# A change to a kernel

A Trainium2 kernel in raw Bass. Each change is traced through the code before it is run; then its result is given, and at the end why.

## The inputs

From the reference program:

~~~python
kernel_name = 'mk_xattn_ffn_d1_seqx_r8_7d4d0a'
~~~

The reference program's inputs, by name, type and shape:

~~~text
x: float32 [32, 128, 128]
ctx_1024: float32 [32, 128, 128]
L0_xattn_W_qkv: float32 [128, 3072]
L0_xattn_W_out: float32 [1024, 128]
L0_xattn_b_out: float32 [128]
L0_ffn_Wg: float32 [16, 128]
L0_ffn_bg: float32 [16]
L0_ffn_Wgu: float32 [16, 128, 256]
L0_ffn_bgu: float32 [16, 256]
L0_ffn_Wd: float32 [16, 128, 128]
L0_ffn_bd: float32 [16, 128]
~~~

## The kernel

This version passes the check below. Parts that the changes do not touch are left out, as marked.

~~~python
from contextlib import ExitStack
import concourse.bass as bass
from concourse import mybir
F32 = mybir.dt.float32
F16 = mybir.dt.float16
I32 = mybir.dt.int32
U32 = mybir.dt.uint32
ALU = mybir.AluOpType
ACT = mybir.ActivationFunctionType
AX = mybir.AxisListType
P = 128
HI, LO = 0, 1
# ... lines 13 to 15 left out
ALPHA = 1.702
LIMIT = 7.0
NOWHERE = 1 << 20
def xattn_moe_kernel(nc, x, ctx, W_qkv, W_out, b_out, Wg, bg, Wgu, bgu, Wd, bd, out):
    NB, S, D = x.shape
    INNER = W_out.shape[0]
    NE = Wg.shape[0]
    DH = 64
    NH = INNER // DH
    PAIRS = NB // 2
    QUADS = NH // 4
    STEPS = 2 * QUADS
    ALLQ = PAIRS * STEPS
    TOK = NB * S
    ROOM = TOK + P
    ROW = P + 2
    BLOCKS = 2 * TOK // P + NE
    BPAIRS = BLOCKS // 2
    WHOLE = 2 * TOK // P // 2
# ... lines 35 to 40 stand in the diff
    results = nc.dram_tensor("results", [2 * TOK, D], F32, kind="Internal").ap()
    magnitudes = nc.dram_tensor("magnitudes", [2, P, 2], F32, kind="Internal").ap()
    bias_gu_rows = nc.dram_tensor("bias_gu_rows", [2, 2, NE * P], F16, kind="Internal").ap()
    bias_d_rows = nc.dram_tensor("bias_d_rows", [2, NE * P], F16, kind="Internal").ap()
    es = ExitStack()
    with es:
        def sb(name, shape, dt=F32):
            return es.enter_context(nc.sbuf_tensor(name, shape, dt))
        def sem(name):
            return es.enter_context(nc.semaphore(name))
        banks = [es.enter_context(nc.psum_tensor(f"bank{i}", [P, 512], F32)) for i in range(8)]
        score_bank = banks[0:2]
        pt_bank, o_bank, qk_bank, misc_bank, ot_bank, out_bank = banks[2:8]
# ... lines 54 to 59 left out
        stage = sb("stage", [P, 4096])
        w_qkv = sb("w_qkv", [P, 2, 3 * INNER], F16)
        w_out = sb("w_out", [P, 2, 8, D], F16)
        w_gu = ctx_sb[:, :, :].rearrange("p b d -> p (b d)").bitcast(F16).rearrange("p (h e n) -> p h e n", h=2, e=NE)
        w_d = sb("w_d", [P, 2, NE, D], F16)
        bias_gu = sb("bias_gu", [P, NE, 256], F16)
        bias_d = sb("bias_d", [P, NE, D], F16)
# ... lines 67 to 78 left out
        scale_from = sb("scale_from", [P, 8])
# ... lines 80 to 82 left out
        ident = sb("ident", [P, P])
        ident16 = sb("ident16", [P, P], F16)
        ones16 = sb("ones16", [P, P], F16)
        before16 = sb("before16", [P, P], F16)
# ... lines 87 to 93 left out
        xT = sb("xT", [P, 2, 2, 512], F16)
        stats = sb("stats", [P, 2, 6])
        mv = sb("mv", [P, 2, 2])
        var_eps = sb("var_eps", [P, 2])
        rstd = sb("rstd", [P, 2])
        shift2 = sb("shift2", [P, 2])
        under2 = sb("under2", [P, 2])
        zeros = sb("zeros", [P, 512])
# ... lines 102 to 109 stand in the diff
        nbias = sb("nbias", [P, 2, 4])
        probs = sb("probs", [P, 2, 4, P])
        pT = sb("pT", [P, 2, 2, 512], F16)
        rsum = sb("rsum", [P, 4])
        o_nat = sb("o_nat", [P, 4, 256])
        oT = sb("oT", [P, 2, 512], F16)
# ... lines 116 to 123 left out
        best_at = sb("best_at", [P, 2, 8], U32)
        egap = sb("egap", [P, 2])
        onehot = sb("onehot", [P, 4, NE])
        chosen16 = sb("chosen16", [P, 2, NE], F16)
        picked = sb("picked", [P, 4, NE])
# ... lines 129 to 142 stand in the diff
        span = hidden[:, :, :, :].rearrange("p k t n -> p (k t n)")
        picks = sb("picks", [P, 8])
        blocks_i = sb("blocks_i", [P, NE], I32)
        table_f = sb("table_f", [P, 4])
        GROUPS = (BLOCKS + 2 + 5) // 6
        experts_row = sb("experts_row", [1, 6 * GROUPS])
        packing = sb("packing", [1, GROUPS])
        expert_groups = sb("expert_groups", [1, GROUPS], I32)
# ... lines 151 to 157 stand in the diff
        score_mm qmax_ok nbias_ok exp_ok pt_mm pt_hi pt_lo pv_mm rsum_ok o_ok ot_mm ot_hi ot_lo out_mm
        x1_ok stat2 stat2_agg rstd2_ok under2_ok shift2_ok y_ok yhalf ylow yT_mm lg_mm rank_mm
        best_ok best_at_ok choice_ok onehot_ok chosen_ok egap_ok
        place_ok next_ok slots_ok denom_ok wgt_ok wgt2_ok row_ok
        table_cols table_mm table_ok cleared
        t_mm t_ok gu_mm gate_ok up_ok sig_ok glu_ok h_ok ht_mm ht_hi ht_lo d_mm z_ok
        sum_ok fin_ok fin_sent""".split()
        s = {n: sem("s_" + n) for n in names}
        block_in = [sem(f"s_block_in{i}") for i in range(NBUF)]
        scattered = [sem(f"s_scattered{i}") for i in range(2)]
        z_sent = [sem(f"s_z_sent{i}") for i in range(NZ)]
# ... lines 169 to 173 left out
        def wait(eng, name, value):
            if not isinstance(value, int) or value > 0:
                eng.wait_ge(s[name], value)
# ... lines 177 to 192 left out
        SPREAD_AFTER = {1: (3, 1), 11: (5, 2)}
# ... lines 194 to 199 left out
        def qk_item(par, t, half):
            which, blk = (t % 4) // 2, 4 * (t // 4) + 2 * (t % 2)
            if which == 0:
                return q_nat[:, par, blk // 2, half, :, :]
            return keys[:, par, half, blk:blk + 2, :]
        def by_two(m):
            return 0 < m // STEPS < PAIRS - 1
        def ends(m):
            return m % 2 == 1 or not by_two(m)
        def columns(m):
            return slice(0, 512) if by_two(m) else slice(m % 2 * 256, m % 2 * 256 + 256)
        def taken(m):
            return sum(ends(k) for k in range(m + 1)) + (not ends(m)) if m >= 0 else 0
# ... lines 213 to 219 stand in the diff
            for q in range(BPAIRS + STAGES):
                body(q, q % NBUF, q // NBUF)
        def tiles(q):
# ... lines 223 to 238 stand in the diff
        d_stage = stage[:, 0:NE * D].rearrange("p (e n) -> p e n", e=NE)
        def d_chunk(p, r):
            return 2 * (p - 2) + r // 4 if 2 <= p < 6 and r in (1, 5) else None
        GU_HIGH = {(15, 1): (0,), (15, 4): (1,), (15, 7): (2,), (16, 3): (3,), (16, 4): (4,), (16, 5): (5,), (17, 3): (6, 7)}
        GU_LOW = {(15, 1): (0,), (15, 4): (1,), (15, 7): (2,), (16, 6): (3, 4), (16, 7): (5,)}
        def gu_part(k):
            half, e4 = k % 2, slice(4 * (k // 2), 4 * (k // 2) + 4)
            return gu_stage[:, half, e4], w_gu[:, HI, e4, half * P:(half + 1) * P], w_gu[:, LO, e4, half * P:(half + 1) * P]
# ... lines 247 to 249 left out
        CHUNKS = TOK // CHUNK
        CLEARED_AFTER = (2, 4, 7, 8, 10, 12, 14)
        sorted_rows = places[0:NE * ROOM, :].rearrange("(e r) w -> e r w", e=NE)
        @block.sync
        def _(sp):
            for c in range(3):
                third = slice(c * INNER, (c + 1) * INNER)
                sp.dma_start(stage[:, third], W_qkv[:, third]).then_inc(in_w[c], 16)
# ... lines 258 to 261 left out
            for h in range(2):
                for c in range(2):
                    for i in range(2):
                        at = 3 * INNER + (2 * h + c) * 256
# ... lines 266 to 271 left out
            def clear(c):
                wait(sp, "cleared", 16 * c)
                if c >= 2:
                    sp.wait_ge(scattered[0], 64 * (c - 1))
                sp.dma_start(sorted_rows[:, c * CHUNK:(c + 1) * CHUNK, :].rearrange("e (p k) w -> p e (k w)", k=DEEP),
                             blank[:, :, :].rearrange("p k w -> p (k w)").unsqueeze(1).to_broadcast([P, NE, DEEP * ROW])
                             ).then_inc(s["cleared"], 16)
            def move_q(q, g):
                sp.wait_ge(s["score_mm"], q * 8 - 2 + 2 * g)
                for t in (4 * g, 4 * g + 1):
# ... lines 282 to 286 left out
                    for odd in range(2):
                        rows = slice(64 * odd, 64 * odd + 64)
# ... lines 289 to 293 left out
            for q in range(1, PAIRS):
                for g in range(2):
                    move_q(q, g)
                if q in SPREAD_AFTER:
                    first, k = SPREAD_AFTER[q]
                    sp.wait_ge(s["absmax"], first + 2)
                    sp.dma_start(magnitudes[k - 1], largest[:, first:first + 2]).then_inc(s["magnitudes_out"], 16)
# ... lines 301 to 311 left out
            sp.dma_start(sorted_rows[:, TOK:ROOM, :].rearrange("e p w -> p e w"),
                         blank[:, 0, :].unsqueeze(1).to_broadcast([P, NE, ROW])).then_inc(s["cleared"], 16)
            sp.wait_ge(s["bias_half"], 3)
            for half in range(2):
                for c in range(2):
                    sp.dma_start(bias_gu_rows[half, c].rearrange("(k f) -> k f", f=16),
                                 bgu_half[:, half, c, :]).then_inc(s["bias_out"], 16)
                sp.dma_start(bias_d_rows[half].rearrange("(k f) -> k f", f=16), bd_half[:, half, :]).then_inc(s["bias_out"], 16)
            sp.wait_ge(s["bias_out"], 16 * 6)
            sp.wait_ge(s["bias_zero"], 2)
            for half in range(2):
                sp.dma_start(bias_gu[half:half + 1].rearrange("o e (c f) -> o e c f", c=2),
                             bias_gu_rows[half:half + 1].rearrange("o c (e f) -> o e c f", e=NE)).then_inc(s["bias_in"], 16)
                sp.dma_start(bias_d[half:half + 1].rearrange("o e f -> o (e f)"), bias_d_rows[half:half + 1]).then_inc(s["bias_in"], 16)
            sp.dma_start(places[NE * ROOM:NE * ROOM + P, :], blank[:, 0, :]).then_inc(s["blank_in"], 16)
            sp.wait_ge(s["cleared"], 16 * (CHUNKS + 1))
            sp.wait_ge(s["blank_in"], 16)
            sp.wait_ge(s["gu_lo"], 6)
            sp.wait_ge(s["table_ok"], 1)
            def load(q, u, i):
                if block_live(q, 0):
                    both = sp.value_load(block_starts[0:1, q:q + 1], min_val=0, max_val=2048 * 2048 - 1)
# ... lines 334 to 347 stand in the diff
            res = results.rearrange("(c p b) d -> c p b d", c=2, p=P)
            for g, (first, n) in enumerate(LAST_GROUPS):
                if g >= 4:
                    sp.wait_ge(s["fin_ok"], g - 3)
                for c in range(2):
                    sp.dma_start(r_in[:, g % 4, c, 0:n], res[c, :, first:first + n]).then_inc(results_in[g % 4], 16)
        @block.scalar
        def _(act):
# ... lines 356 to 362 left out
            act.wait_ge(s["zeroed"], 6)
            nc.scalar.activation(spare[:, :], zeros[:, 0:1], ACT.Copy)
            def scale_ctx(q):
                wait(act, "prep_mm", q)
                nc.scalar.activation(xhat[:, 1, :, :], ctx_sb[:, bass.ds(q * 2, 2), :], ACT.Copy,
                                     scale=scale_to[:, 1:2]).then_inc(s["ctx_ok"], 1)
            act.wait_ge(s["scales"], 1)
            for c in range(2):
                third = slice(c * INNER, (c + 1) * INNER)
                nc.scalar.activation(w_qkv[:, HI, third], stage[:, third], ACT.Copy, scale=scale_to[:, 0:1]).then_inc(s["w_hi"], 1)
                act.wait_ge(s["w_hi"], c + 1)
                nc.scalar.activation(stage[:, third], stage[:, third], ACT.Copy, scale=scale_to[:, 0:1]).then_inc(s["w_scaled"], 1)
            act.wait_ge(s["scales"], 2)
            scale_ctx(0)
            act.wait_ge(s["v_scaled"], 1)
            nc.scalar.activation(w_qkv[:, HI, 2 * INNER:3 * INNER], stage[:, 2 * INNER:3 * INNER], ACT.Copy).then_inc(s["w_hi"], 1)
            act.wait_ge(s["prep_mm"], 1)
            nc.scalar.activation(xT[:, 0, HI, :], misc_bank[:, :], ACT.Copy).then_inc(s["prep_hi"], 1)
# ... lines 381 to 412 left out
            nc.scalar.activation(w_out[:, HI].rearrange("p b n -> p (b n)"), stage[:, 3 * INNER:4096], ACT.Copy,
                                 scale=scale_to[:, 2:3]).then_inc(s["wo_hi"], 1)
            act.wait_ge(s["wo_hi"], 1)
            nc.scalar.activation(stage[:, 3 * INNER:4096], stage[:, 3 * INNER:4096], ACT.Copy,
                                 scale=scale_to[:, 2:3]).then_inc(s["wo_scaled"], 1)
            def weights_high(p, r):
# ... lines 419 to 424 left out
                for k in GU_HIGH.get((p, r), ()):
                    source, high, low = gu_part(k)
                    act.wait_ge(s["scales2"], 2)
                    act.wait_ge(s["ctx_ok"], PAIRS)
                    nc.scalar.activation(high, source, ACT.Copy, scale=scale_to[:, 5:6]).then_inc(s["gu_hi"], 1)
            def steps(p, par):
                for r in range(STEPS):
                    n = p * STEPS + r
                    if live(p, r, 6) and ends(n - 6):
                        wait(act, "ot_mm", n - 5)
                        wait(act, "out_mm", taken(n - 8))
                        at = columns(n - 6)
                        nc.scalar.activation(oT[:, HI, at], ot_bank[:, at], ACT.Copy).then_inc(s["ot_hi"], 1)
                    if live(p, r, 1):
                        b = (r + 1) % 2
                        wait(act, "qmax_ok", n)
                        nc.scalar.activation(nbias[:, b, :], qmax[:, b, :], ACT.Copy, scale=bias_scale).then_inc(s["nbias_ok"], 1)
                        wait(act, "nbias_ok", n)
                        wait(act, "pt_mm", n - 2)
                        for k in range(4):
                            last = nc.scalar.activation(probs[:, b, k, :], score_bank[b][:, k * P:(k + 1) * P],
                                                        ACT.Exp, bias=nbias[:, b, k:k + 1], scale=exp_scale)
                        last.then_inc(s["exp_ok"], 1)
                    if r == (3 if p >= PAIRS else 5) and pair_live(p - 2):
                        wait(act, "best_ok", p * 2 - 2)
                        wait(act, "wgt2_ok", p - 2)
                        for j in range(2):
                            nc.scalar.activation(egap[:, j:j + 1], best[:, j, 0:1], ACT.Exp, bias=best[:, j, 1:2],
                                                 scale=-1.0).then_inc(s["egap_ok"], 1)
                    if live(p, r, 2):
                        wait(act, "pt_mm", n - 1)
                        wait(act, "pv_mm", n - 3)
                        nc.scalar.activation(pT[:, r % 2, HI, :], pt_bank[:, :], ACT.Copy).then_inc(s["pt_hi"], 1)
                    if pair_live(p + 1):
                        copy_qk(p + 1, 1 - par, r)
                    if ORDER[r][0] == "V" and pair_live(p + 1):
# ... lines 461 to 474 stand in the diff
                        wait(act, "yhalf", p * 2 - 2)
                        wait(act, "ylow", p * 2 - 2)
                        for j in range(2):
                            nc.scalar.activation(y[:, j, :], x_sb[:, p * 2 - 2 + j, :], ACT.Identity, bias=shift2[:, j:j + 1],
                                                 scale=rstd2[:, j:j + 1]).then_inc(s["y_ok"], 1)
                    if ORDER[r] == "PREP" and pair_live(p + 2):
                        wait(act, "prep_mm", p + 3)
                        nc.scalar.activation(xT[:, par, HI, :], misc_bank[:, :], ACT.Copy).then_inc(s["prep_hi"], 1)
                    if ORDER[r] == "YT" and pair_live(p - 2):
                        wait(act, "yT_mm", p - 1)
                        nc.scalar.activation(yT[:, :], misc_bank[:, 0:256], ACT.Copy).then_inc(s["misc_free"], 1)
                    if isinstance(p, int):
                        weights_high(p, r)
# ... lines 488 to 523 stand in the diff
                act.dma_start(out[first:first + n].rearrange("b t d -> t b d"), x_sb[:, first:first + n, :]).then_inc(s["fin_sent"], 16)
            act.wait_ge(s["fin_sent"], 16 * len(LAST_GROUPS))
        @block.gpsimd
        def _(pool):
            nc.gpsimd.memset(ident[:, :], 0.0).then_inc(s["zeroed"], 1)
            nc.gpsimd.memset(ident16[:, :], 0.0).then_inc(s["zeroed"], 1)
            nc.gpsimd.memset(ones16[:, :], 1.0).then_inc(s["zeroed"], 1)
            nc.gpsimd.memset(minus_half[:, :], -0.5).then_inc(s["zeroed"], 1)
            nc.gpsimd.memset(ones2[:, :], 1.0).then_inc(s["zeroed"], 1)
            nc.gpsimd.memset(zeros[:, :], 0.0).then_inc(s["zeroed"], 1)
            pool.wait_ge(s["zeroed"], 6)
            for t in (ident, ident16):
                nc.gpsimd.affine_select(out=t[:, :], in_=t[:, :], compare_op=ALU.not_equal, fill=1.0, base=0,
                                        pattern=[[-1, P]], channel_multiplier=1).then_inc(s["consts"], 1)
            nc.gpsimd.affine_select(out=before16[:, :], in_=ones16[:, :], compare_op=ALU.is_gt, fill=0.0, base=0,
                                    pattern=[[1, P]], channel_multiplier=-1).then_inc(s["consts"], 1)
            nc.gpsimd.memset(v[:, :, HI, :, :, DH:VW], 1.0).then_inc(s["ones_v"], 1)
            nc.gpsimd.memset(v[:, :, LO, :, :, DH:VW], 0.0).then_inc(s["ones_v"], 1)
            def inverse_root(ready, count, mean_var, ve, rs, done, adds):
# ... lines 543 to 545 left out
                nc.gpsimd.tensor_tensor(rs[:, :], ve[:, :], minus_half[:, :], ALU.pow).then_inc(s[done], 1)
            def normal_rows(q):
                wait(pool, "rstd_ok", q + 1)
                wait(pool, "prep_mm", q)
                for j in range(2):
                    nc.gpsimd.tensor_scalar(xhat[:, 0, j, :], x_sb[:, q * 2 + j, :], mv[:, j, 0:1], rstd[:, j:j + 1],
                                            ALU.subtract, ALU.mult).then_inc(s["xhat_ok"], 1)
            def row_shift2(q):
                nc.gpsimd.tensor_tensor(under2[:, :], zeros[:, 0:2], mv2[:, :, 0], ALU.subtract).then_inc(s["under2_ok"], 1)
# ... lines 555 to 632 left out
            def steps(p, par):
                adds = adds_before(p)
                for r in range(STEPS):
# ... lines 636 to 644 left out
                    if (p, r) == (0, 4):
                        pool.wait_ge(s["wo_hi"], 1)
                        pool.wait_ge(s["wo_scaled"], 1)
                        nc.gpsimd.tensor_tensor(w_out[:, LO].rearrange("p b n -> p (b n)"), stage[:, 3 * INNER:4096],
                                                w_out[:, HI].rearrange("p b n -> p (b n)"), ALU.subtract).then_inc(s["wo_lo"], 1)
# ... lines 650 to 655 left out
                    if r == 7 and pair_live(p - 1) and p < PAIRS:
                        for j in range(2):
                            wait(pool, "yhalf", p * 2 - 1 + j)
                            nc.gpsimd.tensor_tensor(halves[:, 1 - par, j, :, P:2 * P], y[:, j, :].unsqueeze(1).to_broadcast([P, 2, P]),
                                                    halves[:, 1 - par, j, :, 0:P], ALU.subtract).then_inc(s["ylow"], 1)
                    if r == (3 if p >= PAIRS else 6) and pair_live(p - 2):
                        denominators(p - 2)
                    if r == 4 and p >= PAIRS:
                        finish_rows(p - 2)
                    if (p, r) == (PAIRS + 1, 5):
                        scatter(p - 2, (0, 1))
                    if (p, r) == (PAIRS, 6):
                        scatter(p - 2, (0,), (1,))
                        scatter(p - 2, (1,))
                    if p <= PAIRS and pair_live(p - 3):
                        if r == 0:
                            finish_rows(p - 3)
                        if p == PAIRS and r == 1:
                            scatter(p - 3, (0, 1))
                        elif p < PAIRS and r in (1, 2, 4, 5):
# ... lines 676 to 689 stand in the diff
            count = [0]
            def link(ins):
                count[0] += 1
                ins.then_inc(s["setup"], 1)
# ... lines 694 to 698 left out
            def magnitude(col, ap):
                nc.vector.tensor_reduce(largest[:, col:col + 1], ap, AX.X, ALU.max,
                                        apply_absolute_value=True).then_inc(s["absmax"], 1)
            parts = [0]
            def part_magnitude(ap):
                nc.vector.tensor_reduce(part_largest[:, parts[0]:parts[0] + 1], ap, AX.X, ALU.max,
                                        apply_absolute_value=True).then_inc(s["part_max"], 1)
# ... lines 706 to 713 left out
            def prep_low(q, par, bank=misc_bank):
                wait(dve, "prep_hi", q + 1)
                nc.vector.tensor_tensor(xT[:, par, LO, :], bank[:, :], xT[:, par, HI, :], ALU.subtract).then_inc(s["misc_free"], 1)
            def v_low(q, par, k, bank=misc_bank):
                wait(dve, "v_hi", q * 4 + k + 1)
                heads = slice(8 * (k % 2), 8 * (k % 2) + 8)
                nc.vector.tensor_tensor(v[:, par, LO, k // 2, heads, 0:DH], bank[:, :].rearrange("p (h d) -> p h d", h=8),
                                        v[:, par, HI, k // 2, heads, 0:DH], ALU.subtract).then_inc(s["misc_free"], 1)
            def largest_row(bank, k, at):
                dve.wait_ge(s["largest_mm"], k + 1)
                nc.vector.tensor_reduce(row_max[0:1, :], bank[0:1, at:at + P], AX.X, ALU.max).then_inc(s["row_max_ok"], 1)
# ... lines 725 to 743 left out
            whole, half = both[:, 0:NE], both[:, NE + 1:2 * NE + 1]
# ... lines 745 to 816 left out
            def weights_low(p, r):
# ... lines 818 to 830 left out
                if 7 <= p < 11 and r in (1, 5):
                    dve.wait_ge(s["in_wgu"], 16)
                    at = 2 * (p - 7) + r // 4
# ... lines 834 to 849 left out
            def steps(p, par):
                for r in range(STEPS):
                    n = p * STEPS + r
                    if live(p, r, 6) and ends(n - 6):
                        wait(dve, "ot_hi", taken(n - 6))
                        at = columns(n - 6)
# ... lines 856 to 964 left out
            is_whole, is_half, left, half_key, expert, place, base = (picks[:, k:k + 1] for k in range(7))
# ... lines 966 to 992 left out
            based = place_of(nc.vector.scalar_tensor_tensor(out=base, in0=expert, scalar=float(ROOM // P), in1=base, op0=ALU.mult, op1=ALU.add))
            place_of(nc.vector.tensor_scalar(table_f[:, 0:1], expert, float(NE - 1), None, ALU.min))
            dve.wait_ge(s["setup"], based)
            nc.vector.tensor_scalar(table_f[:, 1:2], place, base, float(NE * ROOM // P), ALU.add, ALU.min).then_inc(s["table_cols"], 1)
            dve.wait_ge(s["table_mm"], 1)
            starts = table_bank[0:1, P:P + BLOCKS].rearrange("o (b t) -> o b t", t=2)
            link(nc.vector.tensor_scalar(first_starts[:, :], starts[:, :, 0], 2.0, None, ALU.mult))
            nc.vector.scalar_tensor_tensor(out=block_starts[:, :], in0=starts[:, :, 1], scalar=4096.0, in1=first_starts[:, :],
                                           op0=ALU.mult, op1=ALU.add).then_inc(s["table_ok"], 1)
            link(nc.vector.memset(experts_row[:, :], 0.0))
            link(nc.vector.tensor_copy(experts_row[:, 2:2 + BLOCKS], table_bank[0:1, 0:BLOCKS]))
            six = experts_row[:, :].rearrange("o (g k) -> o g k", k=6)
            link(nc.vector.tensor_copy(packing[:, :], six[:, :, 5]))
            for k in (4, 3, 2, 1):
                link(nc.vector.scalar_tensor_tensor(out=packing[:, :], in0=packing[:, :], scalar=float(NE), in1=six[:, :, k],
                                                    op0=ALU.mult, op1=ALU.add))
            nc.vector.scalar_tensor_tensor(out=expert_groups[:, :], in0=packing[:, :], scalar=float(NE), in1=six[:, :, 0],
                                           op0=ALU.mult, op1=ALU.add).then_inc(s["table_ok"], 1)
            gate_up_low(6)
# ... lines 1012 to 1042 stand in the diff
                both = r_in[:, g % 4, :, 0:n]
                nc.vector.tensor_tensor(both[:, 0], both[:, 0], both[:, 1], ALU.add).then_inc(s["sum_ok"], 1)
                dve.wait_ge(s["sum_ok"], g + 1)
                rows = x_sb[:, first:first + n, :]
                nc.vector.scalar_tensor_tensor(out=rows, in0=both[:, 0], scalar=scale_from[:, 3:4], in1=rows,
                                               op0=ALU.mult, op1=ALU.add).then_inc(s["fin_ok"], 1)
        @block.tensor
        def _(pe):
            def three(dst, a_hi, a_lo, b_hi, b_lo, start=True, stop=True):
                nc.tensor.matmul(dst, a_hi, b_hi, start=start, stop=False)
                nc.tensor.matmul(dst, a_hi, b_lo, start=False, stop=False)
                return nc.tensor.matmul(dst, a_lo, b_hi, start=False, stop=stop)
            def prep(q, bank=misc_bank):
                wait(pe, "xhat_ok", q * 2 + 2)
                wait(pe, "ctx_ok", q + 1)
                for w in range(2):
                    for j in range(2):
                        last = nc.tensor.transpose(bank[:, (2 * w + j) * P:(2 * w + j + 1) * P], xhat[:, w, j, :], ident[:, :])
                last.then_inc(s["prep_mm"], 1)
            def project_qk(q, par, t, bank=qk_bank):
# ... lines 1063 to 1072 left out
                for i in range(2):
                    col = which * INNER + (blk + i) * P
                    last = three(bank[:, i * 256:i * 256 + 256], w_qkv[:, HI, col:col + P], w_qkv[:, LO, col:col + P],
# ... lines 1076 to 1087 left out
                nc.tensor.transpose(bank[0:1, at:at + P], largest[:, k:k + 1], ident[:, :]).then_inc(s["largest_mm"], 1)
            def spread(bank, k, at):
                pe.wait_ge(s["row_max_ok"], k + 1)
                nc.tensor.matmul(bank[:, at + P:at + P + 1], ones2[0:1, :], row_max[0:1, 0:1], start=True, stop=True).then_inc(s["spread_mm"], 1)
# ... lines 1092 to 1117 left out
            def scores(p, par, r, n):
                j, half, odd = r // 4, (r // 2) % 2, r % 2
                rows, tok = slice(64 * odd, 64 * odd + 64), slice(j * P, j * P + P)
                wait(pe, "exp_ok", n - 1)
                for k in range(4):
# ... lines 1123 to 1129 left out
                    last = three(score_bank[r % 2][:, k * P:(k + 1) * P], a[HI], a[LO], b[HI], b[LO])
                last.then_inc(s["score_mm"], 1)
            def fill(bank, n):
                for k in range(n):
                    nc.tensor.matmul(bank[:, :], ones16[:, :], w_qkv[:, HI, 0:512], start=True, stop=True)
            def steps(p, par):
                for r in range(STEPS):
# ... lines 1137 to 1152 left out
                    if live(p, r, 2):
                        wait(pe, "exp_ok", n - 1)
                        wait(pe, "pt_lo", n - 2)
                        for k in range(4):
                            last = nc.tensor.transpose(pt_bank[:, k * P:(k + 1) * P], probs[:, r % 2, k, :], ident[:, :])
# ... lines 1158 to 1161 left out
                    if pair_live(p + USES[item]):
# ... lines 1163 to 1167 left out
                        elif item == "RANK":
# ... lines 1169 to 1171 left out
                            for at, first in ((NE, before16), (2 * NE, ones16)):
                                nc.tensor.matmul(misc_bank[:, at:at + NE], first[:, :], c1, start=True, stop=False)
                                last = nc.tensor.matmul(misc_bank[:, at:at + NE], ones16[:, :], c0, start=False, stop=True)
# ... lines 1175 to 1177 left out
                        elif item == "YT":
                            wait(pe, "y_ok", p * 2 - 2)
                            for j in range(2):
                                last = nc.tensor.transpose(misc_bank[:, j * P:(j + 1) * P], y[:, j, :], ident[:, :])
                            last.then_inc(s["yT_mm"], 1)
                        else:
                            for j in range(2):
                                last = nc.tensor.matmul(misc_bank[:, j * NE:(j + 1) * NE], yT[:, j * P:(j + 1) * P], wg_T[:, :],
# ... lines 1186 to 1189 left out
                    if live(p, r, 3):
                        vp = par if r >= 3 else 1 - par
                        rr = (r - 3) % STEPS
                        j, half, odd = rr // 4, (rr // 2) % 2, rr % 2
# ... lines 1194 to 1197 left out
                        for k in range(4):
                            head, tok = 8 * half + 2 * k + odd, slice(k * P, k * P + P)
                            last = three(o_bank[:, k * (DH + 1):(k + 1) * (DH + 1)], pT[:, (r + 1) % 2, HI, tok], pT[:, (r + 1) % 2, LO, tok],
                                         v[:, vp, HI, j, head, 0:DH + 1], v[:, vp, LO, j, head, 0:DH + 1])
                        last.then_inc(s["pv_mm"], 1)
                    if live(p, r, 5):
                        wait(pe, "o_ok", n - 4)
                        wait(pe, "ot_lo", taken(n - 6 if ends(n - 6) else n - 7))
                        for k in range(2):
                            at = (n - 5) % 2 * 256 + k * P
                            last = nc.tensor.transpose(ot_bank[:, at:at + P], o_nat[:, (r - 5) % 4, k * P:(k + 1) * P], ident[:, :])
                        last.then_inc(s["ot_mm"], 1)
                    if live(p, r, 6) and ends(n - 6):
# ... lines 1211 to 1213 left out
                        at = columns(n - 6)
                        if at.start // 256 + (n - 6) // 2 * 2 - (n - 6) // 4 * 4 == 0:
                            wait(pe, "x1_ok", (n - 6) // 4)
                        for k in range(at.start // P, at.stop // P):
                            blk = (n - 6) // 2 % 2 * 4 + k
                            last = three(out_bank[:, 0:P], oT[:, HI, k * P:(k + 1) * P], oT[:, LO, k * P:(k + 1) * P],
                                         w_out[:, HI, blk, :], w_out[:, LO, blk, :], start=(blk == 0), stop=(blk == 7))
                        last.then_inc(s["out_mm"], 1)
            over_pairs(pe, steps)
            pe.wait_ge(s["table_cols"], 1)
            for c in range(2):
                to = table_bank[0:1, c * P:c * P + BLOCKS].rearrange("o (g k) -> o g k", k=10)
                for at, where in ((0, slice(0, 8)), (4 * WHOLE // 2, slice(8, 10))):
                    n = where.stop - where.start
                    last = nc.tensor.matmul(to[:, :, where], table_f[:, c:c + 1],
                                            ident[:, at:at + 8 * n].rearrange("p (g k) -> p g k", k=n), start=True, stop=True)
            last.then_inc(s["table_mm"], 1)
            fill(banks[2], 18)
# ... lines 1232 to 1303 stand in the diff
        "L0_ffn_Wgu", "L0_ffn_bgu", "L0_ffn_Wd", "L0_ffn_bd"]
def kernel(**inputs):
    import numpy as _np
    import concourse.bacc as _bacc
    from concourse import mybir as _mybir
# ... lines 1309 to 1311 left out
    for name in _INS:
        a = _np.ascontiguousarray(inputs[name])
        arrays[f"in_{name}_dram"] = a
        args.append(nc.dram_tensor(f"in_{name}_dram", a.shape, _mybir.dt.from_np(a.dtype), kind="ExternalInput").ap())
    shape = inputs["x"].shape
    args.append(nc.dram_tensor("out_0_dram", shape, _mybir.dt.float32, kind="ExternalOutput").ap())
# ... lines 1318 to 1320 left out
~~~

## The check

Each version is built for the chip and then run in the instruction-level simulator with its race detector on. The run must end, and the outputs must be finite and agree with the reference within bounds. A version can fail by a data race, a semaphore race, a deadlock, NaN or inf, wrong values, a read of memory that it has not written, or a refusal by the build. The simulator fills memory that was never written with NaN and refuses most reads of bytes that still belong to an earlier tile. The race detector takes semaphore waits and drains, with what follows from them, as order. Queue order serves between TensorE's matmuls and transposes, except in the row-tile case below; on another engine it does not order a compute instruction's write after an earlier compute instruction's read, whatever the distance. It also counts as data races, when nothing orders them, two engines on one PSUM bank and 32-partition quadrant, reads included; two matmuls from different row tiles of one tiling mode into one bank and quadrant; and two Pool instructions in which different Q7 cores both read or both write the same 16 partitions, the cores being counted from each operand's start partition. A wait on an engine's compute instruction covers its earlier compute instructions. Most reads of SBUF or PSUM bytes last written under another tensor's name are refused, padding included.

## Change 1, to the kernel above

~~~diff
--- before.py
+++ after.py
@@ -35,6 +35,7 @@
     HALF = P // 2
     NBUF = 12
     NZ = 6
+    DEPTH = 4
     VW = DH + 2
     assert S == P and D == P and NE == 16 and STEPS == 8 and BLOCKS == 80
     places = nc.dram_tensor("places", [NE * ROOM + P, ROW], F32, kind="Internal").ap()
@@ -102,8 +103,6 @@
         qkf = sb("qkf", [P, 2, 512])
         q_nat = sb("q_nat", [P, 2, 4, 2, 2, 256], F16)
         q_pad = sb("q_pad", [P, 2, 2, 8, 256], F16)
-        apart = q_pad[:, :, :, :, :].rearrange("p h o b n -> p (h o b n)")[:, 0:7 * 256]
-        bT_apart, hT_apart, ones_apart = apart[:, 0:640], apart[:, 640:1408], apart[:, 1408:1792]
         keys = sb("keys", [P, 2, 2, 8, 256], F16)
         v = sb("v", [P, 2, 2, 2, NH, VW], F16)
         qmax = sb("qmax", [P, 2, 4])
@@ -129,14 +128,16 @@
         slots = sb("slots", [P, 2, 4], U32)
         denom = sb("denom", [P, 2])
         payload = sb("payload", [P, 2, 2, 2, ROW])
-        bT = sb("bT", [P, 2, 2, 2, P], F16)
-        gate = sb("gate", [P, 2, 2, P])
-        up = sb("up", [P, 2, 2, P])
+        tags = sb("tags", [P, NBUF, 2, 2])
+        turned = stage[:, 0:NBUF * 256].bitcast(F16).rearrange("p (b t h n) -> p b t h n", b=NBUF, t=2, h=2)
+        wide = q_nat[:, :, :, :, :, :].rearrange("p a b h i n -> p (a b h i n)").bitcast(F32).rearrange(
+            "p (w k t n) -> p w k t n", w=4, k=DEPTH, t=2)
+        gate, up, sigs, inner = (wide[:, w] for w in range(4))
         sig = sb("sig", [P, 2, 2, P])
         all_largest = sig[:, :, :, :].rearrange("p k t n -> p k (t n)")
         glu = sb("glu", [P, 2, P])
         hidden = sb("hidden", [P, 2, 2, P])
-        hT = sb("hT", [P, 2, 2, 256], F16)
+        hT = keys[:, :, :, :, :].rearrange("p a h b n -> p (a h b n)")[:, 0:DEPTH * 512].rearrange("p (k h n) -> p k h n", k=DEPTH, h=2)
         z = sb("z", [P, NZ, 2, P])
         blank = z[:, :, :, :].rearrange("p a b c -> p (a b c)")[:, 0:4 * ROW].rearrange("p (k w) -> p k w", k=4)
         order = sb("order", [P, 4])
@@ -151,7 +152,7 @@
         block_starts = sb("block_starts", [1, BPAIRS], I32)
         first_starts = sb("first_starts", [1, BPAIRS])
         names = """carrier in_small in_wo in_wd in_wgu
-        zeroed consts apart_ok pad_zero ones_v blank_ok blank_in part_max absmax largest_mm row_max_ok spread_mm scales scales2
+        zeroed consts pad_zero ones_v blank_ok blank_in part_max absmax largest_mm row_max_ok spread_mm scales scales2
         w_hi w_scaled v_scaled w_lo wo_hi wo_scaled wo_lo fac_out d_hi d_lo gu_hi gu_lo magnitudes_out magnitudes_in bias_half bias_zero bias_out bias_in wgT_mm wgT_ok setup
         factors stat stat_agg pool_add rstd_ok xhat_ok ctx_ok x_bias prep_mm prep_hi
         qk_mm qk_copied first_high first_split qk_high act_high act_split qk_split v_mm v_hi misc_free
@@ -213,7 +214,7 @@
         def over_pairs(eng, body):
             for p in range(PAIRS + 2):
                 body(p, p % 2)
-        STAGES = 5
+        STAGES = 6
         def block_live(q, lag):
             return 0 <= q - lag < BPAIRS
         def over_blocks(eng, body):
@@ -223,16 +224,15 @@
             return 1 if q % 5 == 4 else 2
         def sent(q):
             return 16 * sum(tiles(v) for v in range(q % NZ, q + 1, NZ))
-        def rows_apart(half):
-            return hT_apart[:, half * 384:(half + 1) * 384].rearrange("p (t w) -> p t w", t=2)[:, :, 0:HALF]
+        def own(t):
+            return slice(t * HALF, (t + 1) * HALF)
         def wait_sent(eng, q):
             if q >= 0:
                 eng.wait_ge(z_sent[q % NZ], sent(q))
         halves = payload[:, :, :, :, 0:P].bitcast(F16)
-        rows_in = stage[:, 0:NBUF * 2 * ROW].rearrange("p (b t w) -> p b t w", b=NBUF, t=2)
-        rows16 = rows_in[:, :, :, 0:P].bitcast(F16)
-        t_bank = [banks[0][:, :].bitcast(F16), banks[1][:, :].bitcast(F16)]
-        gu_bank, ht_bank, d_bank, table_bank = banks[2:4], banks[4:6], banks[6:8], banks[7]
+        gu_bank, table_bank = banks[0:4], banks[7]
+        ht_part = [banks[4 + k // 2][:, k % 2 * 256:k % 2 * 256 + 256] for k in range(DEPTH)]
+        d_part = [banks[6 + k // 2][:, k % 2 * 256:k % 2 * 256 + 256] for k in range(DEPTH)]
         r_in = ctx_sb[:, 0:NB, :].rearrange("p (u c b) d -> p u c b d", u=4, c=2)
         LAST_GROUPS = [(4 * g, 4) for g in range(NB // 4 - 1)] + [(NB - 4, 2), (NB - 2, 2)]
         gu_stage = stage[:, :].rearrange("p (e f c) -> p c e f", e=NE, c=2)
@@ -334,14 +334,14 @@
                     if q == 0:
                         for par in range(2):
                             sp.wait_ge(scattered[par], 64 * (PAIRS // 2))
-                    if q == NBUF - 1:
-                        sp.wait_ge(s["gu_lo"], 8)
                     wait_sent(sp, q - NBUF)
                     n = P if tiles(q) == 2 else HALF
                     for t, at in enumerate((both % 2048, both // 2048)):
                         place = nc.s_assert_within(at, 0, NE * ROOM // HALF, skip_runtime_bounds_check_because="the table holds no other") * HALF
-                        to = rows_in[:, u, t, :] if tiles(q) == 2 else rows_in[t * HALF:(t + 1) * HALF, u, 0, :]
-                        sp.dma_start(to, places[bass.ds(place, n), :]).then_inc(block_in[u], 16)
+                        to = turned[:, u, t, :, :] if tiles(q) == 2 else turned[:, u, 0, :, own(t)]
+                        sp.dma_start_transpose(to, places[bass.ds(place, n), 0:P].bitcast(F16)).then_inc(block_in[u], 16)
+                        to = tags[:, u, t, :] if tiles(q) == 2 else tags[own(t), u, 0, :]
+                        sp.dma_start(to, places[bass.ds(place, n), P:ROW]).then_inc(block_in[u], 16)
             over_blocks(sp, load)
             for k in range(NZ):
                 sp.wait_ge(z_sent[k], sent(BPAIRS - 1 - (BPAIRS - 1 - k) % NZ))
@@ -461,14 +461,6 @@
                         v_high(p + 1, 1 - par, int(ORDER[r][1]))
                     if r == 1 and pair_live(p + 2):
                         scale_ctx(p + 2)
-                    if (p, r) == (PAIRS, 7):
-                        act.wait_ge(s["score_mm"], ALLQ)
-                        for k in range(2):
-                            nc.scalar.activation(apart[:, k * 896:(k + 1) * 896], zeros[:, :].bitcast(F16)[:, 0:896],
-                                                 ACT.Copy).then_inc(s["apart_ok"], 1)
-                        act.wait_ge(s["apart_ok"], 2)
-                        nc.scalar.activation(ones_apart.rearrange("p (t c) -> p t c", t=2)[:, :, 0:HALF],
-                                             ones16[:, :].rearrange("p (t c) -> p t c", t=2), ACT.Copy).then_inc(s["apart_ok"], 1)
                     if r == 7 and pair_live(p - 1):
                         wait(act, "shift2_ok", p)
                         wait(act, "yT_mm", p - 1)
@@ -488,36 +480,23 @@
             over_pairs(act, steps)
             nc.scalar.activation(spare[:, :], zeros[:, 0:1], ACT.Sigmoid)
             def expert_steps(q, u, i):
-                if block_live(q, 5):
-                    wait(act, "d_mm", q - 4)
-                    wait_sent(act, q - 5 - NZ)
-                    n = tiles(q - 5)
+                if block_live(q, 4):
+                    k, n = (q - 4) % DEPTH, tiles(q - 4) * P
+                    wait(act, "ht_mm", q - 3)
+                    wait(act, "d_mm", q - 7)
+                    nc.scalar.activation(hT[:, k, HI, 0:n], ht_part[k][:, 0:n], ACT.Copy).then_inc(s["ht_hi"], 1)
+                if block_live(q, 1):
+                    k, n = (q - 1) % DEPTH, tiles(q - 1)
+                    wait(act, "gate_ok", q)
+                    wait(act, "glu_ok", q - 4)
+                    nc.scalar.activation(sigs[:, k, 0:n], gate[:, k, 0:n], ACT.Sigmoid, scale=ALPHA).then_inc(s["sig_ok"], 1)
+                if block_live(q, 6):
+                    k, n = (q - 6) % DEPTH, tiles(q - 6)
+                    wait(act, "d_mm", q - 5)
+                    wait_sent(act, q - 6 - NZ)
                     for t in range(n):
-                        nc.scalar.activation(z[:, (q - 5) % NZ, t, :], d_bank[(u + 1) % 2][:, t * P:(t + 1) * P], ACT.Copy,
-                                             scale=rows_in[:, (q - 5) % NBUF, t, P:P + 1]).then_inc(s["z_ok"], 2 // n)
-                if block_live(q, 0):
-                    wait(act, "t_mm", q + 1)
-                    wait(act, "gu_mm", q - 1)
-                    if tiles(q) == 2:
-                        nc.scalar.activation(bT[:, u % 2].rearrange("p a b c -> p (a b c)"), t_bank[u % 2][:, 0:512],
-                                             ACT.Copy).then_inc(s["t_ok"], 1)
-                    else:
-                        to = bT_apart.rearrange("p (t w) -> p t w", t=2)[:, :, 0:256].rearrange("p t (h c) -> p t h c", h=2)
-                        nc.scalar.activation(to[:, :, :, 0:HALF], t_bank[u % 2][:, 0:256].rearrange("p (h t c) -> p t h c", h=2, t=2),
-                                             ACT.Copy).then_inc(s["t_ok"], 1)
-                if block_live(q, 3):
-                    wait(act, "ht_mm", q - 2)
-                    wait(act, "d_mm", q - 4)
-                    if tiles(q - 3) == 2:
-                        nc.scalar.activation(hT[:, (u + 1) % 2, HI, :], ht_bank[(u + 1) % 2][:, 0:256], ACT.Copy).then_inc(s["ht_hi"], 1)
-                    else:
-                        nc.scalar.activation(rows_apart(HI), ht_bank[(u + 1) % 2][:, 0:P].rearrange("p (t c) -> p t c", t=2),
-                                             ACT.Copy).then_inc(s["ht_hi"], 1)
-                if block_live(q, 1):
-                    wait(act, "gate_ok", q)
-                    wait(act, "glu_ok", q - 2)
-                    n = tiles(q - 1)
-                    nc.scalar.activation(sig[:, (u + 1) % 2, 0:n], gate[:, (u + 1) % 2, 0:n], ACT.Sigmoid, scale=ALPHA).then_inc(s["sig_ok"], 1)
+                        nc.scalar.activation(z[:, (q - 6) % NZ, t, :], d_part[k][:, t * P:(t + 1) * P], ACT.Copy,
+                                             scale=tags[:, (q - 6) % NBUF, t, 0:1]).then_inc(s["z_ok"], 2 // n)
             over_blocks(act, expert_steps)
             for g, (first, n) in enumerate(LAST_GROUPS):
                 act.wait_ge(s["fin_ok"], g + 1)
@@ -676,14 +655,15 @@
                             scatter(p - 3, (r // 4,), ((r + 2) % 3,))
             over_pairs(pool, steps)
             def send(q, u, i):
-                if block_live(q, 5):
-                    for t in range(tiles(q - 5)):
-                        wait(pool, "z_ok", q * 2 - 9 + t if tiles(q - 5) == 2 else q * 2 - 8)
-                        to = rows_in[:, (q - 5) % NBUF, t, P + 1:ROW].bitcast(U32)
+                if block_live(q, 6):
+                    n = tiles(q - 6)
+                    for t in range(n):
+                        wait(pool, "z_ok", 2 * (q - 6) + (t + 1) * (2 // n))
+                        to = tags[:, (q - 6) % NBUF, t, 1:2].bitcast(U32)
                         nc.gpsimd.indirect_dma_start(
                             out=results, out_offset=bass.IndirectOffsetOnAxis(ap=to, axis=0),
-                            in_=z[:, (q - 5) % NZ, t, :], in_offset=None,
-                            bounds_check=2 * TOK - 1, oob_is_err=False).then_inc(z_sent[(q - 5) % NZ], 16)
+                            in_=z[:, (q - 6) % NZ, t, :], in_offset=None,
+                            bounds_check=2 * TOK - 1, oob_is_err=False).then_inc(z_sent[(q - 6) % NZ], 16)
             over_blocks(pool, send)
         @block.vector
         def _(dve):
@@ -1012,31 +992,26 @@
             gate_up_low(7)
             def expert_steps(q, u, i):
                 if block_live(q, 2):
+                    k, n = (q - 2) % DEPTH, tiles(q - 2)
                     wait(dve, "sig_ok", q - 1)
                     wait(dve, "h_ok", q - 2)
-                    n = tiles(q - 2)
-                    nc.vector.tensor_tensor(glu[:, 0:n, :], gate[:, u % 2, 0:n], sig[:, u % 2, 0:n], ALU.mult).then_inc(s["glu_ok"], 1)
+                    nc.vector.tensor_tensor(glu[:, 0:n, :], gate[:, k, 0:n], sigs[:, k, 0:n], ALU.mult).then_inc(s["glu_ok"], 1)
                     wait(dve, "glu_ok", q - 1)
-                    wait(dve, "ht_mm", q - 3)
-                    nc.vector.scalar_tensor_tensor(out=hidden[:, u % 2, 0:n], in0=up[:, u % 2, 0:n], scalar=1.0 - LIMIT,
+                    wait(dve, "ht_mm", q - 5)
+                    nc.vector.scalar_tensor_tensor(out=inner[:, k, 0:n], in0=up[:, k, 0:n], scalar=1.0 - LIMIT,
                                                    in1=glu[:, 0:n, :], op0=ALU.max, op1=ALU.mult).then_inc(s["h_ok"], 1)
                 if block_live(q, 1):
+                    k, n = (q - 1) % DEPTH, tiles(q - 1)
                     wait(dve, "gu_mm", q)
-                    wait(dve, "h_ok", q - 2)
-                    b = (u + 1) % 2
-                    bank = gu_bank[b][:, :].rearrange("p (t c f) -> p t c f", t=2, c=2)
+                    wait(dve, "h_ok", q - 4)
+                    bank = gu_bank[k][:, :].rearrange("p (t c f) -> p t c f", t=2, c=2)
                     for c, (to, most, done) in enumerate(((gate, LIMIT, "gate_ok"), (up, 1.0 + LIMIT, "up_ok"))):
-                        n = tiles(q - 1)
-                        last = nc.vector.tensor_scalar(to[:, b, 0:n], bank[:, 0:n, c, :], scale_from[:, 5:6], most, ALU.mult, ALU.min)
-                        last.then_inc(s[done], 1)
-                if block_live(q, 3):
-                    wait(dve, "ht_hi", q - 2)
-                    if tiles(q - 3) == 2:
-                        nc.vector.tensor_tensor(hT[:, (u + 1) % 2, LO, :], ht_bank[(u + 1) % 2][:, 0:256], hT[:, (u + 1) % 2, HI, :],
-                                                ALU.subtract).then_inc(s["ht_lo"], 1)
-                    else:
-                        nc.vector.tensor_tensor(rows_apart(LO), ht_bank[(u + 1) % 2][:, 0:P].rearrange("p (t c) -> p t c", t=2),
-                                                rows_apart(HI), ALU.subtract).then_inc(s["ht_lo"], 1)
+                        nc.vector.tensor_scalar(to[:, k, 0:n], bank[:, 0:n, c, :], scale_from[:, 5:6], most,
+                                                ALU.mult, ALU.min).then_inc(s[done], 1)
+                if block_live(q, 4):
+                    k, n = (q - 4) % DEPTH, tiles(q - 4) * P
+                    wait(dve, "ht_hi", q - 3)
+                    nc.vector.tensor_tensor(hT[:, k, LO, 0:n], ht_part[k][:, 0:n], hT[:, k, HI, 0:n], ALU.subtract).then_inc(s["ht_lo"], 1)
             over_blocks(dve, expert_steps)
             for g, (first, n) in enumerate(LAST_GROUPS):
                 dve.wait_ge(results_in[g % 4], 32 * (g // 4 + 1))
@@ -1232,72 +1207,49 @@
             pe.wait_ge(s["table_ok"], 2)
             pe.wait_ge(s["gu_lo"], 8)
             pe.wait_ge(s["bias_in"], 16 * 4)
-            pe.wait_ge(s["apart_ok"], 3)
-            def plus_bias(dst, a_hi, a_lo, b_hi, b_lo, bias, ones=ones16[:, :], start=True, stop=True):
-                nc.tensor.matmul(dst, ones, bias, start=start, stop=False)
-                return three(dst, a_hi, a_lo, b_hi, b_lo, start=False, stop=stop)
-            def own_rows(t):
-                return ones_apart[:, t * P:(t + 1) * P]
+            def plus_bias(dst, a_hi, a_lo, b_hi, b_lo, bias):
+                nc.tensor.matmul(dst, ones16[:, 0:a_hi.shape[-1]], bias, start=True, stop=False)
+                return three(dst, a_hi, a_lo, b_hi, b_lo, start=False)
             known = {}
-            def load_experts(v, i):
+            def load_experts(v):
                 g = (v + 1) // 3
                 if g not in known:
-                    six = pe.value_load(expert_groups[0:1, i * (NBUF // 3) + g:i * (NBUF // 3) + g + 1], min_val=0, max_val=NE ** 6 - 1)
+                    known.pop(g - 3, None)
+                    six = pe.value_load(expert_groups[0:1, g:g + 1], min_val=0, max_val=NE ** 6 - 1)
                     known[g] = [six // NE ** k % NE for k in range(6)]
             def experts_of(v):
                 g, at = (v + 1) // 3, 2 * ((v + 1) % 3)
                 return known[g][at:at + 2]
+            def portions(v):
+                first, second = experts_of(v)
+                return ((0, P, first), (1, P, second)) if tiles(v) == 2 else ((0, P, second), (0, HALF, first))
             def expert_steps(q, u, i):
-                if u == 0:
-                    known.clear()
-                if block_live(q, 1):
-                    load_experts(u - 1, i)
                 if block_live(q, 0):
-                    pe.wait_ge(block_in[u], i * 32 + 32)
-                    wait(pe, "t_ok", q - 1)
-                    for t in range(tiles(q)):
-                        for h in range(2):
-                            at = (2 * t + h) * P
-                            last = nc.tensor.transpose(t_bank[u % 2][:, at:at + P], rows16[:, u, t, h * P:(h + 1) * P], ident16[:, :])
-                    last.then_inc(s["t_mm"], 1)
-                    if isinstance(q, int) and q < 4:
-                        fill(ht_bank[0], (3, 1, 2, 2)[q])
-                if block_live(q, 1):
-                    wait(pe, "t_ok", q)
-                    wait(pe, "up_ok", q - 2)
-                    b = (u + 1) % 2
-                    if q < 4:
-                        fill(gu_bank[b], 1)
-                    for t, e in enumerate(experts_of(u - 1)):
-                        if tiles(q - 1) == 2:
-                            last = plus_bias(gu_bank[b][:, t * 256:(t + 1) * 256], bT[:, b, t, HI, :], bT[:, b, t, LO, :],
-                                             w_gu[:, HI, e, :], w_gu[:, LO, e, :], bias_gu[:, e, :])
-                        else:
-                            last = plus_bias(gu_bank[b][:, 0:256], bT_apart[:, 2 * t * P:(2 * t + 1) * P], bT_apart[:, (2 * t + 1) * P:(2 * t + 2) * P],
-                                             w_gu[:, HI, e, :], w_gu[:, LO, e, :], bias_gu[:, e, :], own_rows(t), start=(t == 0), stop=(t == 1))
+                    k = q % DEPTH
+                    load_experts(q)
+                    pe.wait_ge(block_in[u], (i + 1) * 64)
+                    wait(pe, "up_ok", q - 3)
+                    if q < DEPTH:
+                        fill(gu_bank[k], 2)
+                    for t, rows, e in portions(q):
+                        last = plus_bias(gu_bank[k][0:rows, t * 256:(t + 1) * 256], turned[:, u, t, HI, 0:rows], turned[:, u, t, LO, 0:rows],
+                                         w_gu[:, HI, e, :], w_gu[:, LO, e, :], bias_gu[:, e, :])
                     last.then_inc(s["gu_mm"], 1)
-                if block_live(q, 0) and u + 1 < NBUF:
-                    load_experts(u, i)
-                if block_live(q, 4):
-                    load_experts(u - 4, i)
                 if block_live(q, 3):
+                    k = (q - 3) % DEPTH
                     wait(pe, "h_ok", q - 2)
+                    wait(pe, "ht_lo", q - 6)
+                    for t in range(tiles(q - 3)):
+                        last = nc.tensor.transpose(ht_part[k][:, t * P:(t + 1) * P], inner[:, k, t, :], ident[:, :])
+                    last.then_inc(s["ht_mm"], 1)
+                if block_live(q, 5):
+                    k = (q - 5) % DEPTH
                     wait(pe, "ht_lo", q - 4)
-                    for t in range(tiles(q - 3)):
-                        last = nc.tensor.transpose(ht_bank[(u + 1) % 2][:, t * P:(t + 1) * P], hidden[:, (u + 1) % 2, t, :], ident[:, :])
-                    last.then_inc(s["ht_mm"], 1)
-                if block_live(q, 4):
-                    wait(pe, "ht_lo", q - 3)
-                    wait(pe, "z_ok", q * 2 - 10)
-                    b = u % 2
-                    for t, e in enumerate(experts_of(u - 4)):
-                        rows = slice(t * P, (t + 1) * P)
-                        if tiles(q - 4) == 2:
-                            last = plus_bias(d_bank[b][:, rows], hT[:, b, HI, rows], hT[:, b, LO, rows],
-                                             w_d[:, HI, e, :], w_d[:, LO, e, :], bias_d[:, e, :])
-                        else:
-                            last = plus_bias(d_bank[b][:, 0:P], hT_apart[:, rows], hT_apart[:, 384 + t * P:384 + (t + 1) * P],
-                                             w_d[:, HI, e, :], w_d[:, LO, e, :], bias_d[:, e, :], own_rows(t), start=(t == 0), stop=(t == 1))
+                    wait(pe, "z_ok", 2 * (q - 8))
+                    for t, rows, e in portions(q - 5):
+                        at = slice(t * P, t * P + rows)
+                        last = plus_bias(d_part[k][0:rows, t * P:(t + 1) * P], hT[:, k, HI, at], hT[:, k, LO, at],
+                                         w_d[:, HI, e, :], w_d[:, LO, e, :], bias_d[:, e, :])
                     last.then_inc(s["d_mm"], 1)
             over_blocks(pe, expert_steps)
 _INS = ["x", "ctx_1024", "L0_xattn_W_qkv", "L0_xattn_W_out", "L0_xattn_b_out", "L0_ffn_Wg", "L0_ffn_bg",
~~~

### Trace

**Step 1. The hunks in order.**
- `DEPTH = 4` is added. The `q_pad` views `apart`, `bT_apart`, `hT_apart` and `ones_apart` are removed.
- New tensor `tags`. `turned` is a view of `stage`. `gate, up, sigs, inner` are views of `q_nat`, and `hT` is a view of `keys`.
- Semaphore `apart_ok` is removed. `STAGES` goes from 5 to 6.
- Banks: `gu_bank` is banks 0..3, `ht_part` is halves of banks 4 and 5, `d_part` is halves of banks 6 and 7, and `table_bank` is still bank 7.
- SP: each pair issues two transposing DMAs and two tag DMAs, and the `gu_lo` 8 wait is dropped.
- ACT: the zeroing of `apart` is dropped. The order is now hT copy, sigmoid, z, with lags 4, 1, 6.
- Pool: `send` moves to lag 6 and reads `tags`.
- DVE: slots are now mod 4, and the hT low part is at lag 4.
- PE: the block transpose is removed. Gate/up is at lag 0, the h transpose at lag 3 and down at lag 5. Half blocks go through `portions`.

**Step 2. Sizes.** The assert gives BLOCKS = 80, so NB = 32, PAIRS = 16 and BPAIRS = 40. `turned` takes 12·256 = 3072 words, which is 6144 fp16 = 12·2·2·128. `wide` takes 8192 fp16 = 4096 fp32 = 4·4·2·128. `hT` takes 4·512 = 2048 of the 8192 fp16 in `keys`. `tags` adds 192 B per partition while `bT`, `gate`, `up` and `hT` give back 2048 B each, so space shrinks.

**Step 3. Can SP write `turned` while `stage` still holds gate/up weights?** `gu_stage` puts expert e at words 256e. Parts 6 and 7 are experts 12..15, from word 3072 on, and `turned` ends at 3072. The kept `sp.wait_ge(s["gu_lo"], 6)` covers parts 0..5. The old ring ended at 3120, hence the dropped wait. This closes.

**Step 4. The DMA operands.** The source is [128, 256] fp16 in DRAM and the destination is [128, 2, 128] in SBUF. For half blocks the source is [64, 256] and the destination [128, 2, 64]. The Trainium skill's page "DMA: Bandwidth & Descriptors" asks for HWDGE, an SBUF destination, a 2-byte dtype and a partition count that is a multiple of 16. All hold: SP issues them, and all transposes are on that one stream. Byte starts are multiples of 128, so they are 32-byte aligned. Whether the builder takes a 3-D output or a dynamic source here is not shown, which leaves a residual risk of refusal.

**Step 5. Count on `block_in`.** Four DMAs of 16 give 64, and PE waits `(i + 1) * 64`. For q = 0 that is 64, for q = 12 it is 128, and for q = 39 (u = 3, i = 3) it is 256. Reuse of slot u needs `wait_sent(sp, q - NBUF)`. That comes after Pool's send, which follows `z_ok`, then `d_mm`, then PE's earlier wait. No early increment can mix in, and ACT's and Pool's reads of `tags` are covered as well.

**Step 6. Half blocks.** For q = 4, `portions` gives `(0, P, second)` and then `(0, HALF, first)`. The second group starts with start=True on partitions 0..63. It clears the bits of two quadrants and overwrites rows 0..63, while rows 64..127 keep the second expert. PE order serves and K stays 128, so there is a single row tile. `ones16[:, 0:64]` matches the 64 columns. The values are right.

**Step 7. `known`.** At trip q the down part needs group (q−4)//3, which is g−1 or g−2. Only g−3 is popped. At q = 44 it needs group 13, loaded at q = 38.

**Step 8. Deadlock?**
- PE trip q waits up_ok q−3 (DVE trip q−3), h_ok q−2 (DVE trip q−1), ht_lo q−4 (DVE trip q−1) and z_ok 2(q−8) (ACT trip q−3).
- ACT trip q waits ht_mm q−3 (PE trip q−1) and gate_ok q (DVE trip q).
- DVE trip q waits sig_ok q−1, gu_mm q (PE trip q−1) and ht_hi q−3. The last is ACT trip q's first instruction, placed before the ACT wait on gate_ok.

No cycle appears.

**Step 9. SBUF slots.** `gate` of block b is rewritten at b+4 under h_ok b+1. `sigs` has glu_ok, `inner` has ht_mm, and `hT` has d_mm q−7, which covers block q−8. The old contents of `q_nat` and `keys` are attention operands, consumed before PE leaves `over_pairs`. Some of their readers stand in left-out lines.

**Step 10. PSUM `gu_bank`.** Each slot is a whole bank. The reuse wait `wait(pe, "up_ok", q - 3)` covers block q−4, and DVE is the only reader. This closes.

**Step 11. PSUM `ht_part`: is the neighbour half in the same bank guarded?** Blocks 0 and 1 are k = 0 and 1, both in bank 4, at columns 0..255 and 256..511.
- PE trip 3 transposes block 0 and ht_mm becomes 1.
- ACT trip 4 does `wait(act, "ht_mm", 1)` and reads bank 4.
- PE trip 4 transposes block 1 into bank 4. Its waits are block_in[4], up_ok ≥ 1, h_ok ≥ 2 and ht_lo ≥ −2, and the last emits nothing.

up_ok 1 and h_ok 2 come from DVE trips up to 3, and those reach back only to ACT's sigmoids up to trip 2. None needs ACT's trip-4 copy or DVE's trip-4 subtraction. So ACT's read of block 0 and PE's write of block 1 are unordered on bank 4, quadrants 0..3. DVE's subtraction of block 0 (ht_hi ≥ 1) against the same PE write is unordered too. In addition, ACT's trip-5 copy of block 1 waits ht_mm 2, d_mm −2 and, only later in the trip, gate_ok 5. DVE's trip-4 subtraction comes after its gate_ok 4, so those two reads of bank 4 are unordered as well.

**Step 12. Does this count, the columns being disjoint?** The skill's PSUM page says a collision is per bank and 32-partition quadrant, whatever the address, and reads count. The check counts it as a data race. The old code alternated whole banks (`ht_bank[(u + 1) % 2]`) and waited for the block two back, so each bank had one block in flight.

**Step 13. `d_part`.** Blocks 0 and 1 share bank 6. PE trip 6 writes block 1 under ht_lo ≥ 2 and z_ok ≥ −4, so no z wait is emitted. ACT trip 6 reads block 0 under d_mm ≥ 1, and nothing orders the two. A middle trip behaves the same: at q = 20, block 15 (k = 3) waits z_ok 24, so blocks up to 11 are evacuated, while ACT may be reading block 14 (k = 2) in the same bank 7.

**Step 14. Weighing.** The semaphores guard slot reuse at distance 4, but two slots share each of banks 4..7 and no wait covers the neighbour. The gap recurs on every odd block. The first one met is bank 4 at trip 4, and it does not depend on values. The only thing that could come earlier is a refusal of the transposing DMA at build, for which no printed line speaks. The forecast is a data race by PSUM bank conflict.

Verdict before the run: it fails with a data race (chance of passing: 5 in 100).

### Result

The version failed with a data race.

~~~text
PsumBankConflict: PSUM bank conflict (core 0): PE WRITE(bank4) and the earlier Activation READ(bank4) both use PSUM bank 4, partitions 0-31, and nothing orders them: the earlier instruction is Activation instruction #1182 and engine PE is only synchronized with Activation instructions through #1180.
Prior Instruction I-4569 : ACT Activation wait:S[s_ht_mm]>=1 out=[dt.float16@keys_set:[[8192, 128], [1, 256]]] in=[dt.float32@bank4_set:[[512, 128], [1, 256]], 0, 1, 0] func=ActivationFunctionType.Copy  update:S[s_ht_hi]++1
Current Instruction I-17199 :  PE Matmult wait:S[s_h_ok]>=2 out=[dt.float32@bank4_set+256:[[512, 128], [1, 128]]] in=[dt.float32@ident_set:[[128, 128], [1, 128]], dt.float32@q_nat_set+3328:[[4096, 128], [1, 128]]] start_tensor_calc=True stop_tensor_calc=True is_transpose=True tile_size=(128, 128) tile_position=(0, 0) 
~~~

## Trying a fix

Step 11 found this: Activation #1182 is block 0's `ht_mm` 1 copy from bank 4, and PE's `h_ok` 2 write at +256 is block 1's transpose. Step 13 covers `d_part`. Alternating banks separates neighbours; each PE write must then wait for the block two back.

~~~diff
--- before.py
+++ after.py
@@ -232,6 +232,6 @@
         halves = payload[:, :, :, :, 0:P].bitcast(F16)
         gu_bank, table_bank = banks[0:4], banks[7]
-        ht_part = [banks[4 + k // 2][:, k % 2 * 256:k % 2 * 256 + 256] for k in range(DEPTH)]
-        d_part = [banks[6 + k // 2][:, k % 2 * 256:k % 2 * 256 + 256] for k in range(DEPTH)]
+        ht_part = [banks[4 + k % 2][:, k // 2 * 256:k // 2 * 256 + 256] for k in range(DEPTH)]
+        d_part = [banks[6 + k % 2][:, k // 2 * 256:k // 2 * 256 + 256] for k in range(DEPTH)]
         r_in = ctx_sb[:, 0:NB, :].rearrange("p (u c b) d -> p u c b d", u=4, c=2)
         LAST_GROUPS = [(4 * g, 4) for g in range(NB // 4 - 1)] + [(NB - 4, 2), (NB - 2, 2)]
@@ -1239,5 +1239,5 @@
                     k = (q - 3) % DEPTH
                     wait(pe, "h_ok", q - 2)
-                    wait(pe, "ht_lo", q - 6)
+                    wait(pe, "ht_lo", q - 4)
                     for t in range(tiles(q - 3)):
                         last = nc.tensor.transpose(ht_part[k][:, t * P:(t + 1) * P], inner[:, k, t, :], ident[:, :])
@@ -1246,5 +1246,5 @@
                     k = (q - 5) % DEPTH
                     wait(pe, "ht_lo", q - 4)
-                    wait(pe, "z_ok", 2 * (q - 8))
+                    wait(pe, "z_ok", 2 * (q - 6))
                     for t, rows, e in portions(q - 5):
                         at = slice(t * P, t * P + rows)
~~~

Block b+2 enters b's bank only after `ht_lo` b+1, which follows both readers, or `z_ok` 2(b+1). That also separates ACT's copy of b+2 from DVE's subtraction of b. PE trip q waits for DVE and ACT trips q-1, which need PE only through q-2, so no cycle appears. Space is unchanged. What remains is a fault hidden behind this one, chiefly the values from the transposing DMA or a race in later trips. Chance of passing: 84 in 100.

The patched version passed the check.

The run confirms that order now exists on banks 4 to 7 for the checker and that the build, the values and the rest of the order hold; the patched version was not run on a chip. The patch cures the fault. It gives up lead: a transpose or a down product now waits for the evacuation of the block two back. The old waits named the block four back, though the down product's `ht_lo` wait, with what follows from it, already reached the block three back once the ring was full. The two pairs of edits were tested only together, so neither is proven alone.

## Why change 1 failed

The check's rule: two engines on one PSUM bank and 32-partition quadrant need an order, reads included. Before the change, `ht_bank[(u + 1) % 2]` and its reuse waits kept one block in flight per bank. A chip is exposed too: the PSUM page measured TensorE writes against ScalarE reads at disjoint columns, with `PSUM_COLLISION` and mostly wrong read data when they overlap.

The trace in hindsight. Step 11 decided it and step 12 gave the rule. Step 13's second fault, in `d_part`, was not reached by the failing run; the patched version mends it with the bank index and `z_ok` at `2 * (q - 6)`. Step 4 left open whether the builder takes the transposing DMA: it built in both versions, and the patched version passed with those lines unchanged. Step 9 rested partly on left-out readers of `q_nat` and `keys`; the pass with the same views settles that for the checker.

To carry over. When a change deepens a PSUM ring by putting two slots in one bank, check each engine's accesses, reads included, against the other engines' accesses to the neighbour slot, as well as the reuse of its own. Waits, with what follows from them, must order every such pair on one bank and quadrant.
